# PSUM tag assignment for the query-broadcast tile and for the last prefix-table step in the steady-state phase of a fused GAT + GCN residual-norm kernel

A Trainium2 kernel in Tile, reviewed for correctness before it was run.

## The reference

~~~python
import numpy as np
import jax
import jax.numpy as jnp
def _softmax(x, axis=-1):
    return jax.nn.softmax(x, axis=axis)
def _gelu(x):
    return jax.nn.gelu(x, approximate=True)
def _silu(x):
    return jax.nn.silu(x)
def _sigmoid(x):
    return jax.nn.sigmoid(x)
def _layernorm(x, axis=-1, eps=1e-5):
    m = jnp.mean(x, axis=axis, keepdims=True)
    v = jnp.var(x, axis=axis, keepdims=True)
    return (x - m) / jnp.sqrt(v + eps)
def _scatter_add(tgt, idx, src, axis=0):
    return tgt.at[idx].add(src)
def _segment_sum(src, seg, n):
    return jax.ops.segment_sum(src, seg, n)
kernel_name = 'mk_adj_resnorm_d2_adj_1024_38a92d'
def setup_inputs(seed: int = 0):
    np.random.seed(seed)
    _w = jnp.asarray
    def _rec_inputs():
        import jax
        import jax.numpy as jnp
        _gk = jax.random.key(seed)
        x = -0.0003929 + 0.9999 * jax.random.normal(jax.random.fold_in(_gk, 1), (32, 512, 1024), jnp.float32)
        _w = (1.0 + jnp.arange(512, dtype=jnp.float32)) ** -0.5
        _w = _w / _w.mean()
        _pij = jnp.clip(0.0625 * _w[:, None] * _w[None, :], 0.0, 1.0)
        _a = jax.random.uniform(jax.random.fold_in(_gk, 2), (512, 512)) < _pij
        _a = jnp.logical_or(_a, jnp.swapaxes(_a, -1, -2))
        _a = jnp.logical_or(_a, jnp.eye(512, dtype=bool))
        _af = _a.astype(jnp.float32)
        _af = _af * jax.random.uniform(jax.random.fold_in(_gk, 3), (512, 512), jnp.float32, 0.05, 0.198159)
        adj = _af
        return x, adj
    x, adj = _rec_inputs()
    def _L0_gnn_setup():
        import jax, jax.numpy as jnp
        import numpy as np
        NEG_SLOPE = 0.01
        key = jax.random.key(seed)
        k1, k2, k3, k4, k5 = jax.random.split(key, 5)
        B, C, N, O = (32, 512, 1024, 512)
        x = jax.random.normal(k1, (B, C, N), dtype=jnp.float32)
        wq = jax.random.normal(k2, (C,), dtype=jnp.float32) * (1.0 / np.sqrt(C))
        wk = jax.random.normal(k3, (C,), dtype=jnp.float32) * (1.0 / np.sqrt(C))
        wm = jax.random.normal(k4, (O, C), dtype=jnp.float32) * (1.0 / np.sqrt(C))
        bm = jax.random.normal(k5, (O,), dtype=jnp.float32) * 0.01
        return {'x': x, 'wq': wq, 'wk': wk, 'wm': wm, 'bm': bm}
    _L0_gnn_all = _L0_gnn_setup()
    _L0_gnn_in = {k: v for k, v in _L0_gnn_all.items() if k in ('wq', 'wk', 'bm', )}
    del _L0_gnn_all
    def _L1_gnn_setup():
        import jax, jax.numpy as jnp
        import numpy as np
        DIM = 199
        K_HOP = 3
        def _khop_support(n, k):
            A = np.eye(n, dtype=np.float64)
            idx = np.arange(n)
            A[idx, (idx + 1) % n] = 1.0
            A[(idx + 1) % n, idx] = 1.0
            S = np.linalg.matrix_power(A, k)
            return (S > 0).astype(np.float32)
        key = jax.random.key(seed)
        kx, kk = jax.random.split(key)
        batch, n, f = (256, DIM, 1024)
        x = jax.random.normal(kx, (batch, n, f), dtype=jnp.float32)
        support = jnp.asarray(_khop_support(n, K_HOP))
        limit = float(np.sqrt(6.0 / (n + n)))
        kernel = jax.random.uniform(kk, (n, n), minval=-limit, maxval=limit, dtype=jnp.float32)
        bias = jnp.zeros((f,), dtype=jnp.float32)
        return {'x': x, 'support': support, 'kernel': kernel, 'bias': bias}
    _L1_gnn_all = _L1_gnn_setup()
    _L1_gnn_in = {k: v for k, v in _L1_gnn_all.items() if k in ('bias', )}
    del _L1_gnn_all
    return {
        "x": x,
        "adj": adj,
        "L0_gnn_wq": _L0_gnn_in["wq"],
        "L0_gnn_wk": _L0_gnn_in["wk"],
        "L0_gnn_bm": _L0_gnn_in["bm"],
        "L1_gnn_bias": _L1_gnn_in["bias"],
    }
def reference(x, adj, L0_gnn_wq, L0_gnn_wk, L0_gnn_bm, L1_gnn_bias):
    import jax
    import jax.numpy as jnp
    def _L0_gnn_ref(x, wq, wk, wm, bm):
        import jax, jax.numpy as jnp
        import numpy as np
        NEG_SLOPE = 0.01
        q = jnp.einsum('c,bcn->bn', wq, x)
        k = jnp.einsum('c,bcn->bn', wk, x)
        scores = q[:, None, :] + k[:, :, None]
        scores = jnp.where(scores > 0, scores, NEG_SLOPE * scores)
        att = jax.nn.softmax(scores, axis=-1)
        agg = jnp.einsum('bcn,bmn->bcm', x, att)
        out = jnp.einsum('oc,bcm->bom', wm, agg) + bm[None, :, None]
        return jax.nn.relu(out)
    def _L1_gnn_ref(x, support, kernel, bias):
        import jax, jax.numpy as jnp
        import numpy as np
        DIM = 199
        K_HOP = 3
        def _khop_support(n, k):
            A = np.eye(n, dtype=np.float64)
            idx = np.arange(n)
            A[idx, (idx + 1) % n] = 1.0
            A[(idx + 1) % n, idx] = 1.0
            S = np.linalg.matrix_power(A, k)
            return (S > 0).astype(np.float32)
        W = support * kernel
        out = jnp.einsum('bnf,nm->bmf', x, W)
        out = out + bias
        return out
    x = _layernorm(x + _L0_gnn_ref(x, L0_gnn_wq, L0_gnn_wk, adj, L0_gnn_bm), axis=-1)
    x = _layernorm(x + _L1_gnn_ref(x, adj, adj, L1_gnn_bias), axis=-1)
    return x
~~~

## The kernel before

This version deadlocked:

~~~text
DeadlockException: Deadlock detected!
Tile oB_0_1042 (needed by I-1043, InstMatmult from kernel.py::550) is waiting for a slot of tag 'B' of pool 'ps' (bufs=1); all of that tag's slots are held by qb_2_993.
If the tiles on a line above must be live at the same time, raise bufs= for their tag or give some of them another tag.
  line 987, in kernel: with _tile.TileContext(nc) as tc:
~~~

~~~python
from contextlib import ExitStack
import concourse.bass as bass
import concourse.tile as tile
from concourse import mybir
from concourse.masks import make_identity
from concourse._compat import with_exitstack
F32 = mybir.dt.float32
BF16 = mybir.dt.bfloat16
I8 = mybir.dt.int8
U32 = mybir.dt.uint32
AF = mybir.ActivationFunctionType
ALU = mybir.AluOpType
AX = mybir.AxisListType
NEG_SLOPE = 0.01
EPS = 1e-5
TINY = 2.0**-126
FAR = -1e30
@with_exitstack
def gat_gcn_resnorm_kernel(
    ctx: ExitStack,
    tc: tile.TileContext,
    x: bass.AP,
    adj: bass.AP,
    wq: bass.AP,
    wk: bass.AP,
    bm: bass.AP,
    bias: bass.AP,
    out: bass.AP,
):
    nc = tc.nc
    P = 128
    B, C, N = x.shape
    CT = C // P
    NT = N // P
    H = 512
    NH = N // H
    CE = C // 2 + 1
    ZW = C + 2
    ZB = ZW + 1
    SC = 32.0
    G = P // 2
    RH = 60
    R = 2 * RH
    NB = N // R + 1
    LAST = N - (NB - 1) * R
    TL = 48
    NS = 2 * ((NB - 1) * RH + TL)
    const = ctx.enter_context(tc.tile_pool(name="const", bufs=1))
    tpool = ctx.enter_context(tc.tile_pool(name="tpool", bufs=2))
    small = ctx.enter_context(tc.tile_pool(name="small", bufs=3))
    single = ctx.enter_context(tc.tile_pool(name="single", bufs=1))
    ps = ctx.enter_context(tc.tile_pool(name="ps", bufs=1, space=bass.MemoryType.PSUM))
    dram = ctx.enter_context(tc.tile_pool(name="dram", bufs=1, space=bass.MemoryType.DRAM))
    ident = const.tile([P, P], F32, name="ident")
    make_identity(nc, ident)
    mhalf = const.tile([P, 1], F32, name="mhalf")
    nc.vector.memset(mhalf, -0.5)
    adj_sb = const.tile([P, CT, C], F32, name="adj_sb")
    nc.sync.dma_start(out=adj_sb, in_=adj.rearrange("(r p) c -> p r c", p=P))
    xall = const.tile([P, 3, CT, N], F32, name="x")
    yall = const.tile([P, CT, N], F32, name="y")
    vall = const.tile([P, CT, N], F32, name="v")
    vec = vall[0 : 3 * CT, CT - 1, 0:P]
    for i, a in enumerate((wq, wk, bm)):
        nc.scalar.dma_start(
            out=vec[i * CT : (i + 1) * CT, :], in_=a.rearrange("(t p) -> t p", p=P)
        )
    nbm = const.tile([P, CT], F32, name="nbm")
    seeds = const.tile([P, 2, H], BF16, name="seeds")
    nc.vector.memset(seeds, 0.0)
    ones = const.tile([P, 1], BF16, name="ones")
    nc.vector.memset(ones, 1.0)
    tri = const.tile([P, 2, G], F32, name="tri")
    nc.vector.memset(tri, 1.0)
    for half in range(2):
        p0 = half * G
        nc.gpsimd.affine_select(
            out=tri[p0 : p0 + G, 0, :], in_=tri[p0 : p0 + G, 0, :], pattern=[[-2, G]],
            compare_op=ALU.is_ge, fill=0.0, base=half * RH, channel_multiplier=1,
        )
        nc.gpsimd.affine_select(
            out=tri[p0 : p0 + G, 1, :], in_=tri[p0 : p0 + G, 1, :], pattern=[[2, G]],
            compare_op=ALU.is_ge, fill=0.0, base=-2 - half * RH, channel_multiplier=-1,
        )
    nc.vector.memset(tri[:, :, 0:1], 1.0)
    for row, i in ((0, 0), (G, 1)):
        nc.vector.memset(tri[row : row + 1, i, :], 1.0)
        nc.vector.memset(tri[row : row + 1, 1 - i, :], 0.0)
    el = const.tile([P, 2], F32, name="el")
    nc.vector.memset(el[:, 0:1], 1.0)
    nc.vector.memset(el[:, 1:2], NEG_SLOPE)
    nc.vector.memset(el[0:1, :], 0.0)
    nc.vector.memset(el[G : G + 1, :], 0.0)
    nel = const.tile([P, 2], F32, name="nel")
    nc.vector.tensor_scalar(nel, el, -1.0, None, ALU.mult)
    first = const.tile([P, 2 * N - P], BF16, name="first")
    nc.vector.memset(first, TINY)
    nc.gpsimd.affine_select(
        out=first, in_=first, pattern=[[-1, 2 * N - P]], compare_op=ALU.is_ge,
        fill=0.0, base=N - P - 1, channel_multiplier=1,
    )
    zrow = const.tile([P, NT, ZW], F32, name="zrow")
    zs = const.tile([P, NB, ZB], F32, name="zs")
    nc.vector.memset(zs, 0.0)
    nc.vector.memset(zs[:, :, 0:1], FAR)
    nc.vector.memset(zs[:, :, C + 1 : ZW], 1.0)
    for row in (0, G):
        nc.vector.memset(zs[row : row + 1, :, C + 1 : ZW], 0.0)
    xs, vs = {}, {}
    for b in range(B):
        xs[b] = xall[:, b % 3]
        vs[b] = vall if b < B - 2 else xall[:, (b - 1) % 3]
    def load(b, ct):
        nc.sync.dma_start(out=xs[b][:, ct, :], in_=x[b, ct * P : (ct + 1) * P, :])
    for b in range(3):
        for ct in range(CT):
            load(b, ct)
        if b == 1:
            nc.sync.dma_start(out=yall[:, 0], in_=bias.partition_broadcast(P))
    tdb = [dram.tile([3 * NS, ZW], F32, name=f"td{i}", tag=f"td{i}") for i in range(2)]
    for td in tdb:
        nc.sync.dma_start(
            out=td.rearrange("(s u) c -> s u c", u=3)[N:NS, 0, :], in_=zs[P + N - NS : P, 0, 0:ZW]
        )
        odd = td.rearrange("(s w u) c -> s w (u c)", w=2, u=3)
        for r in range(0, NS // 2, P):
            n = min(P, NS // 2 - r)
            nc.sync.dma_start(
                out=odd[r : r + n, 1, ZW : 3 * ZW].rearrange("p (j c) -> p j c", j=2),
                in_=zs[0:n, 0:2, 0:ZW],
            )
    wb = const.tile([P, 7, CT // 2, CE], F32, name="wb")
    w1 = adj_sb
    left, right = slice(0, CE), slice(CE, ZW)
    def bank(tag, shape, name):
        return ps.tile(shape, F32, name=name, tag=tag)
    def turn_weights():
        pt = bank("T", [P, N], "pt_v")
        nc.tensor.transpose(pt[:, 0 : 3 * CT], vec, ident[0 : 3 * CT, 0 : 3 * CT])
        for i in range(2):
            nc.vector.tensor_copy(wb[:, 2 * i + 1, :, 0], pt[:, 2 * i : 2 * i + 2])
            nc.vector.tensor_copy(wb[:, 2 * i, :, CE - 1], pt[:, CT + 2 * i : CT + 2 * i + 2])
        nc.vector.tensor_scalar(nbm, pt[:, 2 * CT : 3 * CT], -1.0, None, ALU.mult)
        for ct in (2, 3, 0, 1):
            pt = bank("ABCT"[ct], [P, C], f"pt_{ct}")
            for ot in range(CT):
                nc.tensor.transpose(
                    pt[:, ot * P : (ot + 1) * P], adj_sb[:, ot, ct * P : (ct + 1) * P], ident
                )
            i = 2 * (ct // 2)
            nc.vector.tensor_copy(wb[:, i, ct % 2, 0 : CE - 1], pt[:, C // 2 : C])
            nc.scalar.copy(wb[:, i + 1, ct % 2, 1:CE], pt[:, 0 : C // 2])
        for to, of, less in ((4, 1, 0), (5, 3, 4), (6, 2, 5), (1, 3, 1)):
            nc.vector.tensor_tensor(wb[:, to], wb[:, of], wb[:, less], ALU.subtract)
    def seed_bias():
        part = yall[:, 1, 0:H].bitcast(BF16)
        b0 = yall[:, 0]
        nc.vector.tensor_tensor(b0[:, H:N], b0[:, H:N], b0[:, 0:H], ALU.subtract)
        for i, row in enumerate((0, 32, 64)):
            nc.vector.tensor_copy(part, b0)
            nc.vector.tensor_copy(
                seeds[row : row + 1].rearrange("p h c -> p (h c)"), part[row : row + 1]
            )
            if i < 2:
                nc.vector.tensor_tensor(b0, b0, part, ALU.subtract)
    lo, hi = slice(0, H), slice(H, N)
    C2 = C // 2
    ws = const.tile([P, 3, CT // 2, C2], F32, name="ws")
    a11, a12 = w1[:, 0 : CT // 2, 0:C2], w1[:, CT // 2 : CT, 0:C2]
    a21, a22 = w1[:, 0 : CT // 2, C2:C], w1[:, CT // 2 : CT, C2:C]
    def square_weights():
        nc.vector.scalar_tensor_tensor(w1, adj_sb, SC, adj_sb, ALU.mult, ALU.mult)
        for ct in range(CT):
            w = w1[:, ct, ct * P : (ct + 1) * P]
            nc.vector.scalar_tensor_tensor(w, ident, SC, w, ALU.mult, ALU.add)
        nc.vector.tensor_tensor(ws[:, 0], a21, a22, ALU.add)
        nc.vector.tensor_tensor(ws[:, 1], ws[:, 0], a11, ALU.subtract)
        nc.vector.tensor_tensor(ws[:, 2], a12, ws[:, 1], ALU.subtract)
        nc.vector.tensor_tensor(a21, a11, a21, ALU.subtract)
    quarters = {
        "A11": a11, "A12": a12, "A22": a22,
        "S1": ws[:, 0], "S2": ws[:, 1], "S3": a21, "S4": ws[:, 2],
    }
    lq = const.tile([P, 2 * NB * G], F32, name="lq")
    lw = lq.rearrange("p (k g) -> p k g", g=G)
    rows = const.tile([P, NT, 3 * ZW], F32, name="rows")
    info = {}
    ranks = {}
    due = {}
    us = {}
    ops = {}
    zps = {}
    tabs = {}
    tds = {}
    mixes = {}
    bws = {}
    qbs = {}
    junks = {}
    tops = {}
    halves = {
        "P1": ("A11", 0, "A"), "P2": ("A12", 2, "C"), "P3": ("S4", 3, "B"), "P4": ("A22", 6, "A"),
        "P5": ("S1", 4, "B"), "P6": ("S2", 5, "A"), "P7": ("S3", 1, "A"),
    }
    order = [
        (g, f"P{p}", i)
        for g, p in (
            (0, 2), (0, 1), (0, 5), (0, 6), (0, 3), (0, 7), (1, 2), (0, 4),
            (1, 5), (1, 1), (1, 3), (1, 6), (1, 7), (1, 4),
        )
        for i in range(2)
    ]
    NP = len(order)
    Q = 2 * P
    def side(b, g, name):
        xb = xs[b]
        if name[0] == "A":
            c, n = (int(i) - 1 for i in name[1:])
            n, c = c, n
            return xb[:, 2 * c : 2 * c + 2, n * H + g * Q : n * H + (g + 1) * Q]
        i = int(name[1]) - 1
        if g == 1 and b > 2:
            return rows[:, i, :].rearrange("p (u c) -> p u c", u=3)[:, 0:3:2, 0:Q]
        of = vall if g == 1 else yall
        return of[:, 2:4, i * Q : (i + 1) * Q]
    def mix(b, g, *some, by=nc.vector):
        for i in some:
            of, op, more = {
                1: ("A21", ALU.add, "A22"), 2: ("S1", ALU.subtract, "A11"),
                3: ("A11", ALU.subtract, "A21"), 4: ("A12", ALU.subtract, "S2"),
            }[i]
            by.tensor_tensor(side(b, g, f"S{i}"), side(b, g, of), side(b, g, more), op)
    def project(b, i, j=None):
        for g, name, m in order[i : i + 1 if j is None else j]:
            a, w, at = halves[name]
            first = name in ("P1", "P2", "P5")
            if first and m == 0:
                zps[g, at] = bank(at, [P, 2, H], f"zp_{at}_{b}_{g}")
            for c in range(2):
                nc.tensor.matmul(
                    zps[g, at][:, m, 0:CE],
                    side(b, g, a)[:, c, m * P : (m + 1) * P],
                    wb[:, w, c, :],
                    start=first and c == 0,
                    stop=c == 1,
                    skip_group_check=not first,
                )
    def keep(b, g, *some):
        for what in some:
            at, half, n, seen = {
                "p1": ("A", right, 0, False), "p5": ("B", left, 4, False),
                "u2": ("A", left, 0, False), "11": ("C", right, 0, True),
                "12": ("B", left, 0, True), "22": ("A", left, 4, True), "21": ("A", right, 4, False),
            }[what]
            to = zrow[:, n + 2 * g : n + 2 * g + 2, half]
            of = zps[g, at][:, :, 0:CE]
            if seen:
                nc.vector.tensor_tensor(to, of, to, ALU.add)
            else:
                nc.scalar.copy(to, of)
    def peak(b):
        tops[b] = small.tile([P, 1], F32, name=f"q8_{b}", tag="q8")
        nc.vector.tensor_reduce(tops[b], zrow[:, :, 0], AX.X, ALU.max)
        info[b] = small.tile([P, NT], F32, name=f"kc_{b}", tag="kc")
    def ends(b):
        nc.vector.tensor_copy(info[b][1], zrow[:, :, C + 1])
        nc.vector.memset(zrow[:, :, C + 1], 1.0)
    def spread(b, to="lq"):
        qb = bank("B", [P, N], f"qb_{b}")
        for nt in range(NT):
            nc.tensor.transpose(
                qb[:, nt * P : (nt + 1) * P], zrow[:, nt, 0:1].to_broadcast([P, P]), ident
            )
        mx = bank("C", [P, N], f"mx_{b}")
        nc.tensor.transpose(mx[:, 0:P], tops.pop(b).to_broadcast([P, P]), ident)
        qmax = small.tile([P, 1], F32, name=f"qmax_{b}", tag="qmax")
        bw = small.tile([P, 2], F32, name=f"bw_{b}", tag="bw")
        nc.vector.tensor_reduce(qmax, mx[:, 0:P], AX.X, ALU.max)
        nc.vector.tensor_scalar(bw, nel, qmax, None, ALU.mult)
        if to == "v":
            qs = vall[:, b, :]
            nc.scalar.copy(qs, qb)
            qb = qs
        else:
            qs = lq[:, 0:N]
            nc.scalar.copy(qs, qb)
        td = tdb[b % 2]
        rank = single.tile([P, NT], F32, name=f"rank_{b}", tag="rank")
        ranki = single.tile([P, NT], U32, name=f"ranki_{b}", tag="ranki")
        sgn = single.tile([P, NT], F32, name=f"sgn_{b}", tag="sgn")
        ranks[b] = (rank, ranki)
        tds[b] = td
        bws[b] = bw
        info[b] = (qs, info[b], sgn, qmax)
        qbs[b] = qb
        junk = yall[:, 1] if b < 2 else tpool.tile([P, ZW], F32, name=f"junk_{b}", tag="ts")
        junks[b] = junk.bitcast(I8)
    def place(b, *some, turned=None):
        rank, ranki = ranks[b]
        qs = qbs[b]
        for nt in some:
            o = N - P - nt * P
            lt = junks[b][:, 0:N]
            nc.vector.scalar_tensor_tensor(
                lt, qs, zrow[:, nt, 0:1], first[:, o : o + N],
                ALU.subtract, ALU.is_lt, accum_out=rank[:, nt : nt + 1],
            )
        if turned is None:
            turned = some
        if not turned:
            return
        n0, n1 = turned[0], turned[-1] + 1
        nc.vector.tensor_scalar(ranki[:, n0:n1], rank[:, n0:n1], 3.0, None, ALU.mult)
    def send(b, nt):
        td, ranki = tds[b], ranks[b][1]
        sc = nc.gpsimd.indirect_dma_start(
            out=td[:, :],
            out_offset=bass.IndirectOffsetOnAxis(ap=ranki[:, nt : nt + 1], axis=0),
            in_=zrow[:, nt, :],
            in_offset=None,
            bounds_check=3 * N - 3,
            oob_is_err=False,
        )
        tc.declare_no_dep(sc.ins, group=f"sc_{b}", reason="ranks are distinct")
        tc.add_to_no_dep_group(f"sc_{b}", sc.ins)
    def count(b, nt):
        qs, kc, sgn, qmax = info[b]
        sg = junks[b][:, N : 2 * N]
        nc.scalar.activation(
            sg, qs, AF.Sign, bias=kc[:, nt : nt + 1], accum_out=sgn[:, nt : nt + 1]
        )
    def share(b):
        qs, kc, sgn, qmax = info[b]
        half = single.tile([P, NT], U32, name=f"half_{b}", tag="half")
        nc.vector.tensor_scalar(half, sgn, -0.25, 0.25 * N - 0.25, ALU.mult, ALU.add)
        idx = single.tile([P, NT], U32, name=f"idx_{b}", tag="idx")
        nc.vector.tensor_scalar(idx, half, 2.0, None, ALU.mult)
        t = single.tile([P, 2, NT], F32, name=f"tk_{b}", tag="tk")
        nc.vector.tensor_scalar(t[:, 0, :], kc, qmax, 0.0, ALU.add, ALU.min)
        nc.vector.tensor_scalar(t[:, 1, :], kc, qmax, 0.0, ALU.add, ALU.max)
        tl = single.tile([P, NT], F32, name=f"tl_{b}", tag="tl")
        nc.vector.scalar_tensor_tensor(tl, t[:, 0, :], NEG_SLOPE, t[:, 1, :], ALU.mult, ALU.add)
        ac = single.tile([P, NT, 3], F32, name=f"ac_{b}", tag="ac")
        nc.scalar.activation(ac[:, :, 1], t[:, 0, :], AF.Exp, scale=1.0 - NEG_SLOPE)
        nc.scalar.activation(ac[:, :, 2], t[:, 1, :], AF.Exp, scale=NEG_SLOPE - 1.0)
        info[b] = (idx, ac, kc, tl)
    def fetch(b):
        zd = tds[b].rearrange("(s u) c -> s u c", u=3)
        full = zd[0 : (NB - 1) * R, 0, :].rearrange("(j q p) c -> q p j c", q=2, p=RH)
        for half in range(2):
            r = (NB - 1) * R + half * RH
            n = min(RH, N - r)
            nc.sync.dma_start(
                out=zs[half * G + 1 : half * G + 1 + n, NB - 1, 0:ZW], in_=zd[r : r + n, 0, :]
            )
        for j0, j1 in ((0, 2), (NB - 2, NB - 1), (2, NB - 2)):
            for half in range(2):
                nc.sync.dma_start(
                    out=zs[half * G + 1 : half * G + 1 + RH, j0:j1, 0:ZW],
                    in_=full[half, :, j0:j1, :],
                )
    def weigh(b, part, by=nc.vector):
        bw = bws[b]
        if part == 0:
            w = single.tile([P, 2, NB], F32, name=f"w_{b}", tag="w")
            tabs[b] = w
        w = tabs[b]
        some = ((NB - 2, NB), (0, 2)) if part == 0 else ((0, NB - 2), (2, NB))
        for i, (j0, j1) in enumerate(some):
            nc.scalar.activation(
                w[:, i, j0:j1], zs[:, j0:j1, 0], AF.Exp,
                bias=bw[:, i : i + 1], scale=el[:, i : i + 1],
            )
        for i, (j0, j1) in enumerate(some):
            if part == 1:
                j0, j1 = max(j0, 1), min(j1, NB - 1)
            k = j0 - 1 if i == 0 else NB - 1 + j0
            by.tensor_tensor(
                lw[:, k : k + j1 - j0],
                tri[:, i, :].unsqueeze(1).to_broadcast([P, j1 - j0, G]),
                w[:, i, j0:j1].unsqueeze(2).to_broadcast([P, j1 - j0, G]),
                ALU.mult,
            )
        if part == 1:
            ends = w.rearrange("p i j -> p (i j)")[:, 0 : 2 * NB : 2 * NB - 1]
            nc.vector.tensor_tensor(
                lw[:, 2 * NB - 2 :], tri, ends.unsqueeze(2).to_broadcast([P, 2, G]), ALU.mult
            )
    def table(b, step, by=nc.gpsimd, on=None):
        td = tds[b].rearrange("(s w u) c -> s w u c", w=2, u=3)
        tp = bank("T", [P, 2, H], f"tp_{b}_{step}")
        js = (NB - 1 - step, step)
        ks = (js[0] - 1 if js[0] else 2 * NB - 2, 2 * NB - 1 if js[1] == NB - 1 else NB - 1 + js[1])
        for h in range(2):
            for i, j in enumerate(js):
                nc.tensor.matmul(
                    tp[i * G : (i + 1) * G, h, 0:CE], lw[:, ks[i], :],
                    zs[:, j, 1 + h * CE : 1 + (h + 1) * CE], start=True, stop=True,
                )
        if step < NB // 2:
            ts = tpool.tile([P, ZW], F32, name=f"ts_{b}_{step}", tag="ts")
        else:
            ts = zs[:, NB - 1 - step if step < NB - 1 else NB // 2 + 1, 1:ZB]
        nc.scalar.copy(ts.rearrange("p (h c) -> p h c", h=2), tp[:, :, 0:CE])
        for i, j in enumerate(js):
            to = j - 1 + 2 * i
            if 0 <= to < NB and i == 0:
                by.tensor_copy(zs[0:1, to, 1:ZW], ts[0:1, 0 : ZW - 1])
            elif 0 <= to < NB and on is not None:
                on.tensor_copy(zs[G : G + 1, to, 1:ZW], ts[G : G + 1, 0 : ZW - 1])
            elif 0 <= to < NB:
                nc.scalar.copy(zs[G : G + 1, to, 1:ZW], ts[G : G + 1, 0 : ZW - 1])
        for i, j in enumerate(js):
            n = RH if j < NB - 1 else TL
            nc.sync.dma_start(
                out=td[j * RH : j * RH + n, 0, 1 + i, 1:ZW],
                in_=ts[i * G + 1 : i * G + 1 + n, 0 : ZW - 1],
            )
    def pick(b, mt):
        idx = info[b][0]
        nc.gpsimd.indirect_dma_start(
            out=rows[:, mt, :],
            out_offset=None,
            in_=tds[b].rearrange("(s u) c -> s (u c)", u=3),
            in_offset=bass.IndirectOffsetOnAxis(ap=idx[:, mt : mt + 1], axis=0),
            bounds_check=N,
            oob_is_err=False,
        )
    def own(b, k0=0, k1=NT):
        idx, ac, kc, tl = info[b]
        if k0 == 0:
            g = rows.rearrange("p k (u c) -> p k u c", u=3)
            ra = single.tile([P, NT, 3], F32, name=f"ra_{b}", tag="ra")
            mixes[b] = (g, ra)
        g, ra = mixes[b]
        n, ks = k1 - k0, slice(k0, k1)
        t = single.tile([P, NT], F32, name=f"s_{b}_{k0}", tag="s")[:, 0:n]
        nc.vector.tensor_tensor(t, g[:, ks, 0, 0], kc[:, ks], ALU.add)
        nc.vector.scalar_tensor_tensor(t, t, NEG_SLOPE, t, ALU.mult, ALU.max)
        nc.vector.tensor_tensor(t, t, tl[:, ks], ALU.subtract)
        nc.scalar.activation(ac[:, ks, 0], t, AF.Exp)
    def norm(b, k0=0, k1=NT):
        idx, ac, kc, tl = info[b]
        g, ra = mixes[b]
        n, ks = k1 - k0, slice(k0, k1)
        den = single.tile([P, NT], F32, name=f"den_{b}_{k0}", tag="den")[:, 0:n]
        nc.vector.tensor_tensor(ra[:, ks], g[:, ks, :, C + 1], ac[:, ks], ALU.mult)
        nc.vector.tensor_reduce(den, ra[:, ks], AX.X, ALU.add)
        nc.vector.reciprocal(den, den)
        nc.vector.tensor_tensor(
            ra[:, ks], ac[:, ks], den.unsqueeze(2).to_broadcast([P, n, 3]), ALU.mult
        )
    def shares(b, k0=0, k1=NT):
        own(b, k0, k1)
        norm(b, k0, k1)
    def scale(b, some):
        g, ra = mixes[b]
        for k in some:
            u = g[:, k, 1, 1 : C + 1]
            nc.scalar.activation(u, u, AF.Copy, scale=ra[:, k, 1:2])
    def gain(b, some):
        g, ra = mixes[b]
        for i in (2, 0):
            for k in some:
                u = g[:, k, 1, 1 : C + 1]
                nc.vector.scalar_tensor_tensor(
                    u, g[:, k, i, 1 : C + 1], ra[:, k, i : i + 1], u, ALU.mult, ALU.add
                )
        for k in some:
            us.setdefault(b, []).append(g[:, k, 1, 1 : C + 1])
    def stats(key, t):
        who = "_".join(str(i) for i in key)
        st = small.tile([P, NH, 6], F32, name=f"st_{who}", tag="st")
        for h in range(NH):
            nc.vector.bn_stats(st[:, h, :], t[:, h * H : (h + 1) * H])
        mv = small.tile([P, 2], F32, name=f"mv_{who}", tag="mv", bufs=4)
        nc.vector.bn_aggr(mv, st)
        due[key] = [t, mv]
    def root(*key):
        mv = due[key][1]
        rs = small.tile([P, 1], F32, name="rs_" + "_".join(str(i) for i in key), tag="rs", bufs=4)
        nc.gpsimd.tensor_scalar(rs, mv[:, 1:2], EPS, None, ALU.add)
        nc.gpsimd.tensor_tensor(rs, rs, mhalf, ALU.pow)
        due[key].append(rs)
    def shift(*key):
        t, mv, rs = due[key]
        nb = small.tile([P, 1], F32, name="nb_" + "_".join(str(i) for i in key), tag="nb")
        nc.vector.scalar_tensor_tensor(nb, mv[:, 0:1], -1.0, rs, ALU.mult, ALU.mult)
        due[key].append(nb)
    def apply(*key, by=None):
        t, mv, rs, nb = due.pop(key)
        if by is None:
            nc.scalar.activation(t, t, AF.Identity, bias=nb, scale=rs)
        else:
            by.tensor_scalar(t, t, rs, nb, ALU.mult, ALU.add)
    def turn(b, ot, at="C"):
        ub = us[b]
        op = bank(at, [P, N], f"op_{b}_{ot}")
        for mt in range(NT):
            nc.tensor.transpose(
                op[:, mt * P : (mt + 1) * P], ub[mt][:, ot * P : (ot + 1) * P], ident
            )
        tops[b, ot] = op
    def add(b, ot):
        sm = small.tile([P, 1], F32, name=f"sm_{b}_{ot}", tag="sm", bufs=2)
        nc.vector.scalar_tensor_tensor(
            yall[:, ot], tops.pop((b, ot)), nbm[:, ot : ot + 1], xs[b][:, ot], ALU.max, ALU.add,
            accum_out=sm,
        )
        due[0, b, ot] = sm
    def settle(b, ot):
        sm = due[0, b, ot]
        nm, sq, r = (
            small.tile([P, 1], F32, name=f"{i}_{b}_{ot}", tag=i) for i in ("nm", "sq", "r")
        )
        nc.scalar.activation(nm, sm, AF.Copy, scale=-1.0 / N)
        nc.scalar.activation(xs[b][:, ot], yall[:, ot], AF.Square, bias=nm, accum_out=sq)
        nc.gpsimd.tensor_scalar(r, sq, N * EPS, None, ALU.add)
        nc.gpsimd.tensor_tensor(r, r, mhalf, ALU.pow)
        due[0, b, ot] = nm, r
    def finish(b, ot):
        nm, r = due.pop((0, b, ot))
        nb = small.tile([P, 1], F32, name=f"nb_{b}_{ot}", tag="nb0", bufs=2)
        nc.scalar.activation(nb, nm, AF.Copy, scale=r)
        nc.scalar.activation(yall[:, ot], yall[:, ot], AF.Identity, bias=nb, scale=r)
    y1, y2 = yall[:, 0 : CT // 2], yall[:, CT // 2 : CT]
    parts = {
        "Y11": y1[:, :, lo], "Y12": y1[:, :, hi], "Y21": y2[:, :, lo], "Y22": y2[:, :, hi],
        "T3": y1[:, :, hi], "T4": y1[:, :, lo],
    }
    def part(b, name):
        if name in parts:
            return parts[name]
        i = int(name[1]) - 1
        if b < B - 2:
            u = rows[:, 5 + i, :].rearrange("p (u c) -> p u c", u=3)
            return u[:, 0:3:2, 0:H]
        return vall[:, i, :].rearrange("p (a f) -> p a f", f=H)
    def sums(b, *some):
        for name in some:
            of, less = {
                "T1": ("Y12", "Y11"), "T2": ("Y22", "T1"), "T3": ("Y22", "Y12"), "T4": ("Y21", "T2"),
            }[name]
            nc.vector.tensor_tensor(part(b, name), part(b, of), part(b, less), ALU.subtract)
    def layer1(b):
        v = vs[b]
        row = {"u": slice(0, CT // 2), "v": slice(CT // 2, CT)}
        def seed(at):
            o = ops[b, at] = bank(at, [P, 2, H], f"o{at}_{b}")
            for m in range(2):
                nc.tensor.matmul(o[:, m, :], ones.to_broadcast([P, P]), seeds[:, "AB".index(at), :], start=True, stop=True)
        def make(w, y, at, m, some=range(CT // 2)):
            first = at == "C"
            if first and m == 0:
                ops[b, at] = bank(at, [P, 2, H], f"o{at}_{b}")
            for a in some:
                nc.tensor.matmul(
                    ops[b, at][:, m, :], quarters[w][:, a, m * P : (m + 1) * P],
                    part(b, y)[:, a, :], start=first and a == 0, stop=a == CT // 2 - 1,
                    skip_group_check=not first,
                )
        def read(at, of, half, seen, m=None):
            to, o = v[:, row[of], half], ops[b, at]
            if m is not None:
                to, o = to[:, m, :], o[:, m, :]
            if seen:
                nc.vector.tensor_tensor(to, o, to, ALU.add)
            else:
                nc.scalar.copy(to, o)
        mul = []
        for of in (
            ("A11", "Y11", "A"), ("S1", "T1", "B"), ("S2", "T2", "A"), ("A12", "Y21", "C"),
            ("S3", "T3", "A"), ("S4", "Y22", "B"), ("A22", "T4", "A"),
        ):
            for m in range(2):
                mul.append(lambda *some, of=(*of, m): make(*of, *some))
        what = {
            "p1": ("A", "u", lo, False), "p5": ("B", "v", hi, False), "u2": ("A", "u", hi, False),
            "12": ("B", "u", hi, True), "22": ("A", "v", hi, True), "11": ("C", "u", lo, True),
            "21": ("A", "v", lo, False),
        }
        return seed, mul, lambda name, m=None: read(*what[name], m)
    def stats1(b, *some):
        for mt in some:
            stats((1, b, mt), vs[b][:, mt])
    def roots(b, *some):
        for mt in some:
            root(1, b, mt)
    def ready(b, *some):
        for mt in some:
            shift(1, b, mt)
        for mt in some:
            apply(1, b, mt)
            store(b, mt)
    def store(b, mt):
        nc.sync.dma_start(out=out[b, mt * P : (mt + 1) * P, :], in_=vs[b][:, mt])
    names = ("p1", "p5", "u2", "11", "22", "12", "21")
    def rest(b, after):
        seed, mul, read = layer1(b)
        seed("A")
        for i in range(len(mul)):
            if i == 2:
                seed("B")
            mul[i]()
            if i == 0:
                finish(b, CT - 1)
                sums(b, "T2")
            if b == B - 1 and i > 5:
                read(names[i // 2], i % 2)
            elif i % 2:
                read(names[i // 2])
            if i == 2:
                sums(b, "T3")
            if i == 3:
                sums(b, "T4")
            after(i)
    def last(b):
        parted = {}
        def half(mt, h):
            if mt not in parted:
                parted[mt] = small.tile([P, NH, 6], F32, name=f"st_1_{b}_{mt}", tag="st")
            nc.vector.bn_stats(parted[mt][:, h, :], vs[b][:, mt, h * H : (h + 1) * H])
        def whole(mt):
            half(mt, 0)
            mv = small.tile([P, 2], F32, name=f"mv_1_{b}_{mt}", tag="mv", bufs=4)
            nc.vector.bn_aggr(mv, parted[mt])
            due[1, b, mt] = [vs[b][:, mt], mv]
            root(1, b, mt)
        def done(mt):
            shift(1, b, mt)
            t, mv, rs, nb = due.pop((1, b, mt))
            nc.scalar.activation(t[:, lo], t[:, lo], AF.Identity, bias=nb, scale=rs)
            nc.vector.tensor_scalar(t[:, hi], t[:, hi], rs, nb, ALU.mult, ALU.add)
            for some in (lo, hi):
                nc.sync.dma_start(out=out[b, mt * P : (mt + 1) * P, some], in_=t[:, some])
        def after(i):
            if i in (5, 7):
                ready(b - 1, i - 5, i - 4)
            if i in (3, 5):
                stats1(b - 1, i - 3, i - 2)
                roots(b - 1, i - 3, i - 2)
            if i in (8, 9):
                half(i - 6, 1)
            if i in (10, 11):
                stats1(b, i - 10)
                roots(b, i - 10)
            if i in (12, 13):
                whole(i - 10)
            if i == 12:
                ready(b, 0, 1)
        rest(b, after)
        done(2)
        done(3)
    def phase(s, mid, new, old):
        seed, mul, read = layer1(s)
        more = new + 1 < B
        def rank(*some):
            for nt in some:
                place(new, nt, turned=(nt - 1, nt) if nt % 2 else ())
                if nt == 0:
                    ends(new)
                count(new, nt)
        finish(s, CT - 1)
        seed("A")
        table(mid, NB - 1)
        mul[0]()
        mul[1]()
        pick(mid, 0)
        pick(mid, 1)
        rank(0)
        read("p1")
        seed("B")
        mul[2]()
        mul[3]()
        rank(1)
        send(new, 0)
        send(new, 1)
        pick(mid, 2)
        pick(mid, 3)
        sums(s, "T2")
        rank(2)
        read("p5")
        mul[4]()
        mul[5]()
        rank(3)
        send(new, 2)
        send(new, 3)
        if new < B - 1:
            pick(mid, 4)
        sums(s, "T4")
        read("u2")
        mul[6]()
        mul[7]()
        rank(4)
        sums(s, "T3")
        rank(5)
        send(new, 4)
        send(new, 5)
        if new < B - 1:
            pick(mid, 5)
        read("11")
        mul[8]()
        mul[9]()
        rank(6)
        rank(7)
        send(new, 6)
        send(new, 7)
        if new < B - 1:
            pick(mid, 6)
            pick(mid, 7)
        fetch(new)
        if more:
            mix(new + 1, 0, 1, 2)
        read("22")
        mul[10]()
        mul[11]()
        shares(mid, 0, NT // 2)
        scale(mid, range(NT // 2))
        read("12")
        mul[12]()
        mul[13]()
        if more:
            mix(new + 1, 0, 4, 3)
        gain(mid, (0, 1))
        read("21")
        gain(mid, (2, 3))
    kept = {
        3: (0, "p1", "11"), 5: (0, "p5"), 7: (0, "u2"), 9: (0, "12"), 11: (0, "22"), 15: (0, "21"),
        17: (1, "p5"), 19: (1, "p1", "11"), 21: (1, "12"), 23: (1, "u2"), 25: (1, "22"), 27: (1, "21"),
    }
    kept[21], kept[23] = (), (1, "u2", "12")
    def whole(b, before={}, after={}):
        mix(b, 0, 1, 2, 4, 3)
        mix(b, 1, 1, 2, 4, 3)
        for i in range(NP):
            for f in before.get(i, ()):
                f()
            project(b, i)
            if kept.get(i):
                keep(b, *kept[i])
            for f in after.get(i, ()):
                f()
    def begin():
        turn_weights()
        whole(0)
        square_weights()
        peak(0)
        spread(0, "v")
        ends(0)
        for some in ((0,), (1, 2), (3, 4), (5, 6), (7,)):
            place(0, *some)
            for nt in some:
                send(0, nt)
        fetch(0)
        seed_bias()
        whole(
            1,
            before={
                21: (lambda: weigh(0, 0),),
                24: (lambda: table(0, 0),),
                26: (lambda: table(0, 1), lambda: weigh(0, 1)),
            },
            after={
                i: (lambda z=z: count(0, z),) for z, i in enumerate((3, 7, 10, 14, 17, 21))
            },
        )
        peak(1)
        spread(1, "v")
        ends(1)
        def pair(nt):
            place(1, nt, nt + 1)
            send(1, nt)
            send(1, nt + 1)
        def gather():
            for mt in range(NT // 2):
                pick(0, mt)
            fetch(1)
            for mt in range(NT // 2, NT):
                pick(0, mt)
        whole(
            2,
            before={
                0: (lambda: pair(0), lambda: table(0, 2), lambda: count(0, 6)),
                2: (lambda: pair(4), lambda: table(0, 3), lambda: count(0, 7)),
                4: (lambda: pair(2), lambda: table(0, 4), lambda: share(0)),
                5: (lambda: pair(6), lambda: table(0, 5)),
                7: (lambda: table(0, 6),),
                9: (lambda: table(0, 7),),
                11: (lambda: table(0, 8),),
                12: (gather,),
                13: (lambda: count(1, 0), lambda: count(1, 1)),
                16: (lambda: count(1, 2), lambda: count(1, 3)),
                19: (lambda: count(1, 4), lambda: count(1, 5)),
                23: (lambda: count(1, 6), lambda: count(1, 7), lambda: weigh(1, 0)),
                25: (lambda: table(1, 0),),
                27: (lambda: table(1, 1),),
            },
        )
    def opening():
        shares(0, 0, NT // 2)
        scale(0, range(NT // 2))
        weigh(1, 1)
        gain(0, (0, 1))
        table(1, 2)
        gain(0, (2, 3))
        table(1, 3)
        peak(2)
        shares(0, NT // 2, NT)
        scale(0, range(NT // 2, NT))
        gain(0, range(NT // 2, NT))
        share(1)
        for ot in range(CT):
            turn(0, ot, "CA"[ot % 2])
            table(1, 4 + ot)
            add(0, ot)
            settle(0, ot)
            if ot > 0:
                finish(0, ot - 1)
            if ot == CT - 1:
                sums(0, "T1")
            load(3, ot)
        spread(2)
        phase(0, 1, 2, None)
    def slot(s):
        new, mid, old = s + 2, s + 1, s - 1
        def step(i, j=None):
            for i in range(i, i + 1 if j is None else j):
                project(new, i)
                if kept.get(i):
                    keep(new, *kept[i])
        step(0, 2)
        stats1(old, 0)
        step(2, 4)
        shares(s, NT // 2, NT)
        scale(s, (4, 5))
        step(4, 6)
        stats1(old, 1)
        roots(old, 0, 1)
        scale(s, (6, 7))
        mix(new, 1, 1, 2)
        step(6, 8)
        gain(s, (4, 5))
        step(8, 10)
        mix(new, 1, 4, 3)
        gain(s, (6, 7))
        step(10, 12)
        stats1(old, 2)
        weigh(mid, 0)
        step(12, 16)
        stats1(old, 3)
        roots(old, 2, 3)
        weigh(mid, 1)
        step(16, 18)
        table(mid, 0)
        step(18, 20)
        for mt in (0, 1):
            shift(1, old, mt)
            apply(1, old, mt, by=nc.vector)
            store(old, mt)
        table(mid, 1)
        step(20, 22)
        table(mid, 2)
        share(mid)
        step(22, 24)
        table(mid, 3)
        for mt in (2, 3):
            shift(1, old, mt)
            apply(1, old, mt, by=nc.vector)
            store(old, mt)
        turn(s, 0)
        add(s, 0)
        settle(s, 0)
        step(24)
        table(mid, 4)
        turn(s, 1)
        add(s, 1)
        settle(s, 1)
        finish(s, 0)
        step(25)
        table(mid, 5)
        turn(s, 2)
        add(s, 2)
        settle(s, 2)
        finish(s, 1)
        step(26)
        table(mid, 6)
        peak(new)
        step(27)
        turn(s, 3)
        add(s, 3)
        settle(s, 3)
        finish(s, 2)
        sums(s, "T1")
        table(mid, 7)
        if new + 1 < B:
            for ot in range(CT):
                load(new + 1, ot)
        spread(new)
        phase(s, mid, new, old)
    def end():
        s, mid, old = B - 2, B - 1, B - 3
        weigh(mid, 0, by=nc.gpsimd)
        for mt in range(NT // 2, NT):
            pick(s, mt)
        stats1(old, 0, 1)
        table(mid, 0, by=nc.vector)
        roots(old, 0, 1)
        table(mid, 1, by=nc.vector)
        weigh(mid, 1)
        table(mid, 2, by=nc.vector)
        stats1(old, 2)
        ready(old, 0)
        table(mid, 3, by=nc.vector)
        roots(old, 2)
        stats1(old, 3)
        ready(old, 1)
        table(mid, 4, by=nc.vector)
        roots(old, 3)
        ready(old, 2)
        shares(s, NT // 2, NT)
        scale(s, (4, 5))
        table(mid, 5)
        ready(old, 3)
        share(mid)
        gain(s, (4, 5))
        scale(s, (6, 7))
        table(mid, 6)
        gain(s, (6, 7))
        table(mid, 7)
        turn(s, 0, "A")
        turn(s, 1, "B")
        table(mid, NB - 1)
        turn(s, 2, "C")
        turn(s, 3, "A")
        some = {1: (0, 1), 2: (2, 3, 4), 3: (5, 6, 7)}
        for ot in range(CT):
            add(s, ot)
            settle(s, ot)
            if ot > 0:
                finish(s, ot - 1)
            if ot == CT - 1:
                sums(s, "T1")
            for mt in some.get(ot, ()):
                pick(mid, mt)
        def after(i):
            if i in (3, 9):
                k = (i - 3) * 2 // 3
                shares(mid, k, k + NT // 2)
                scale(mid, range(k, k + NT // 2))
            if i in (5, 7):
                gain(mid, (i - 5, i - 4))
            if i == 9:
                gain(mid, range(NT // 2, NT))
        rest(s, after)
        for ot in range(CT):
            turn(mid, ot, "TCBA"[ot])
        for ot in range(CT):
            add(mid, ot)
            settle(mid, ot)
            if ot > 0:
                finish(mid, ot - 1)
            if ot == CT - 1:
                sums(mid, "T1")
        last(mid)
    with tc.manual_schedule():
        begin()
        opening()
        for s in range(1, B - 2):
            slot(s)
        end()
_INS = ["x", "adj", "L0_gnn_wq", "L0_gnn_wk", "L0_gnn_bm", "L1_gnn_bias"]
_OUTS = [((32, 512, 1024), "float32")]
def kernel(**inputs):
    import numpy as _np
    import concourse.bacc as _bacc
    import concourse.tile as _tile
    from concourse import mybir as _mybir
    from concourse.bass_utils import run_bass_kernel_spmd as _run
    nc = _bacc.Bacc("TRN2", target_bir_lowering=False, num_devices=1)
    arrays, args = {}, []
    for name in _INS:
        a = _np.ascontiguousarray(inputs[name])
        arrays[f"in_{name}_dram"] = a
        args.append(nc.dram_tensor(f"in_{name}_dram", a.shape, _mybir.dt.from_np(a.dtype), kind="ExternalInput").ap())
    for i, (shape, dtype) in enumerate(_OUTS):
        dt = _mybir.dt.from_np(_np.dtype(dtype))
        args.append(nc.dram_tensor(f"out_{i}_dram", shape, dt, kind="ExternalOutput").ap())
    with _tile.TileContext(nc) as tc:
        gat_gcn_resnorm_kernel(tc, *args)
    r = _run(nc, [arrays], core_ids=[0])
    got = tuple(r.results[0][f"out_{i}_dram"] for i in range(len(_OUTS)))
    return got[0]
~~~

## The change

In the steady state the ranking step reads the broadcast query row straight from PSUM throughout a phase, while the second layer's Winograd products need accumulators A, B and C in that phase. The change puts the broadcast tile under tag T whenever it stays in PSUM, leaving B for the layer-1 accumulator. The one prefix-table step inside the phase, which used T, takes a new `at` argument and borrows C before the layer's C product starts. The start-up path, which copies the broadcast into `vall`, keeps tag B.

~~~diff
--- before.py
+++ after.py
@@ -264,9 +264,9 @@
     def ends(b):
         nc.vector.tensor_copy(info[b][1], zrow[:, :, C + 1])
         nc.vector.memset(zrow[:, :, C + 1], 1.0)
     def spread(b, to="lq"):
-        qb = bank("B", [P, N], f"qb_{b}")
+        qb = bank("B" if to == "v" else "T", [P, N], f"qb_{b}")
         for nt in range(NT):
             nc.tensor.transpose(
                 qb[:, nt * P : (nt + 1) * P], zrow[:, nt, 0:1].to_broadcast([P, P]), ident
             )
@@ -384,11 +384,11 @@
             ends = w.rearrange("p i j -> p (i j)")[:, 0 : 2 * NB : 2 * NB - 1]
             nc.vector.tensor_tensor(
                 lw[:, 2 * NB - 2 :], tri, ends.unsqueeze(2).to_broadcast([P, 2, G]), ALU.mult
             )
-    def table(b, step, by=nc.gpsimd, on=None):
+    def table(b, step, by=nc.gpsimd, on=None, at="T"):
         td = tds[b].rearrange("(s w u) c -> s w u c", w=2, u=3)
-        tp = bank("T", [P, 2, H], f"tp_{b}_{step}")
+        tp = bank(at, [P, 2, H], f"tp_{b}_{step}")
         js = (NB - 1 - step, step)
         ks = (js[0] - 1 if js[0] else 2 * NB - 2, 2 * NB - 1 if js[1] == NB - 1 else NB - 1 + js[1])
         for h in range(2):
             for i, j in enumerate(js):
@@ -660,9 +660,9 @@
                     ends(new)
                 count(new, nt)
         finish(s, CT - 1)
         seed("A")
-        table(mid, NB - 1)
+        table(mid, NB - 1, at="C")
         mul[0]()
         mul[1]()
         pick(mid, 0)
         pick(mid, 1)
~~~

## The check

The check is the build for the chip, then a run in the instruction-level simulator with its race detector on. The run must end, and the outputs must be finite and agree with the reference within bounds. The ways it can end:

A. it passes
B. a data race: two accesses to the same memory (SBUF, PSUM or DRAM) that nothing orders, a PSUM bank conflict among them
C. a semaphore race: a wait that different increments can meet, or an increment or clear that is not ordered with a wait and can change what the wait sees
D. deadlock or hang: instructions wait on each other for ever, whether the build finds the cycle, the simulator stops, or the run times out
E. NaN or inf turns up in an output or on the way
F. wrong values: finite, but they differ from the reference by more than the check allows
G. a read of memory that was never written or still holds another tile's data, or an access out of bounds
H. the build refuses the kernel: no space, an operand or instruction that the hardware rules do not allow, or a check of the builder such as low-precision accumulation
I. the chip stops the program with an error

## The review, before the run

PSUM has four tags with `bufs=1`. The largest tile of each tag is `[P, N]` or `[P, 2, H]` fp32, which is 4 KiB or two banks, so the eight banks are full. Every tag must be traced in code order.

**T.** `spread(new)` first writes `qb` after `table(mid, 7)`, whose `nc.scalar.copy(ts...)` is already issued. `qb` is read by one ScalarE copy and by `place(new, 0..7)`, ending at `rank(7)`. The only other T user in a phase was `table(mid, NB - 1)`, which is now on C. The next T tile is `table(mid, 0)` in the following `slot`, or in `end`, after `rank(7)`. Safe.

**C.** `mx` is released by the `qmax` reduce. `tp_{mid}_8` follows and is released by its ScalarE copy. `oC` is first written at `mul[6]`, after that copy, and "11" reads it before the next slot's P2. No engine has to pass a later instruction to free C.

**B.** `seed("B")` follows the last B read of `project` ("12", at index 23). `qb` no longer sits there. The old cycle is gone: PE waited at `seed("B")`, while `rank(6)` and `rank(7)` sat behind DVE's `read("11")`.

**A.** `seed("A")` follows "21" of `project` at index 27, or `add(0, 3)` in `opening`. Safe.

**`lq` overlap.** `spread` overwrites `lq[:, 0:N]`, which is weight blocks k = 0..15 of 64 columns. With NB = 9, step 8 has `js = (0, 8)` and `ks = (16, 17)`, columns 1024..1151, untouched. Step 7 uses k = 0 and 15 and is issued earlier. `weigh` rewrites `lq` only after the `count` calls.

**`zs` at step 8.** `ts` is `zs[:, 5]`, consumed by steps 3 and 5. No carry is written, because `to` is -1 and 9. `fetch(new)` comes later and is tracked by Tile.

**Bank conflicts.** The ScalarE copy and DVE `place` both read `qb`. Tile serialises same-bank accesses by two engines within a tensor. PE meanwhile writes A, B and C, which are other banks. `place` has one PSUM tensor input, which is legal.

**Accumulation flags.** Each `m` or `h` half has its own bank. Table matmuls write partitions 0–63 and 64–127, so their quadrants differ and each is start/stop. `oC` starts afresh at `a == 0`. The seeds set the bits that A and B accumulate on.

**SBUF slots after the old stopping point.** `junk_b` and `ts` share a tag with two slots, and step 8 takes none. `kc` needs at most three; `mv` and `rs` need four and have `bufs=4`. `sgn`, `idx`, `ac` and `ra` are each last read before the next batch's first write. In `last`, `st` needs three.

**Uninitialised reads.** `qb` is written over all 1024 columns, only `mx[:, 0:P]` is read, and `tp[:, :, 0:CE]` is written on all 128 partitions.

**Numerics.** The Winograd sums close in both layers. U3 + P5 gives block 22, U2 + P5 + P3 gives 12, and the negated T4 gives 21 by addition. Bias seeds lo and hi−lo cancel correctly. `r` carries 1/√N = 1/32, matched by `SC = 32`. Moving `qb` changes no value.

**DRAM.** `send(new)` and `pick(mid)` use opposite `tdb` entries. Batch `new-2` finished its picks in the earlier phase.

**Least trust.** In `end`, `turn(s, 3, "A")` is written before `add(s, 0)`, which frees the A tile of `turn(s, 0, "A")`. If slots were granted in strict whole-program order, this would block. With order kept per engine, DVE reaches `add(s, 0)` needing only earlier PE work, so it resolves. The earlier build stopped before reaching this code.

Chances: A 73%, B 5%, C 1%, D 10%, E 2%, F 5%, G 2%, H 1%, I 1%.

Forecast: A

## The result

The version produced NaN or inf.

~~~text
NonfiniteError: td0_133 has 256 nan elements, 0.12970168612191957% of the runs that the gather moves
~~~

## The repair

A later version passed the same check. Against the failing version:

~~~diff
--- before.py
+++ after.py
@@ -125,6 +125,10 @@
         odd = td.rearrange("(s w u) c -> s w (u c)", w=2, u=3)
         for r in range(0, NS // 2, P):
             n = min(P, NS // 2 - r)
+            nc.sync.dma_start(
+                out=odd[r : r + n, 0, ZW : 3 * ZW].rearrange("p (j c) -> p j c", j=2)[:, :, 0:1],
+                in_=zs[0:n, 0:2, 1:2],
+            )
             nc.sync.dma_start(
                 out=odd[r : r + n, 1, ZW : 3 * ZW].rearrange("p (j c) -> p j c", j=2),
                 in_=zs[0:n, 0:2, 0:ZW],
~~~

## Why

The fault lies in the DRAM table `td`. It is untouched by the change, and it became visible only once the build got past the slot deadlock.

**Layout.** `NB = N // R + 1` is 9 and `NS = 2 * ((NB - 1) * RH + TL)` is 2 × 528 = 1056. Each `td` is `[3 * NS, ZW]`, which is 1056 records of three sub-rows `u`, each `ZW` = 514 elements long. The gather `pick` views it as `"(s u) c -> s (u c)"`, so each index moves a whole record of 3 × 514 = 1542 elements. Its index is `2 * half`, always an even record.

**Who writes an even record.**
- `u = 0`: `send` writes all 514 columns at row `3 * rank`. The tail `[N:NS, 0, :]` is filled during setup.
- `u = 1` and `u = 2`: only `table` writes them, through `out=td[j * RH : j * RH + n, 0, 1 + i, 1:ZW]`. Steps 0 to 8 cover every `j` for both `i`, so all 528 even records are reached, but the columns start at 1.
- The setup fill `odd[r : r + n, 1, ZW : 3 * ZW]` has `w = 1`, so it covers odd records only.

Column 0 of `u = 1` and `u = 2` in every even record is therefore never written. In the simulator it holds NaN.

**The count.** One gather takes 128 records, one per partition. Two holes in each give 256 NaN elements. The gather moves 128 × 1542 = 197376 elements, and 256 / 197376 is 0.129702%. Both numbers agree with the message. The first `pick` in code order is `pick(0, mt)` with `mt = 0`, in `gather` of `begin`. It reads `tdb[0]`, created as `td{i}` with `i = 0`, which fits `td0_133`. The exact count also indicates that the rest of the gathered records held no NaN.

**The repair.** It adds one DMA inside the existing setup loop. `odd[r : r + n, 0, ZW : 3 * ZW]`, split with `j=2` and cut to `[:, :, 0:1]`, is exactly column 0 of `u = 1, 2` in even records. Four trips of 128 and one of 16 cover all 528, for both `tdb` entries. The source `zs[0:n, 0:2, 1:2]` is 0.0, because `zs` was cleared and only columns 0 and `C + 1` were set afterwards. Neither `send` nor `table` writes those bytes later, so one fill serves all batches.

The read of unwritten DRAM is really removed. No output depended on it, however. `own` reads `g[:, ks, 0, 0]`, `norm` reads column `C + 1`, `scale` and `gain` read `1 : C + 1`. The scratch uses of `rows` through `side` and `part` are written before they are read. For the result itself, the repair satisfies the check without changing any value used.

The retagging of T, B and C is not altered by the repair, and a later version with it passed. The evidence does not show why the odd records are filled whole. A gather of only the needed columns is another conceivable remedy, not run.

## On a chip

By the code, the stray words would do no harm on a chip: the gather would carry whatever DRAM held into column 0 of `u = 1` and `u = 2` of `rows`, and no instruction reads those places before overwriting them. This rests on the code alone. The objection comes from the simulator, which fills unwritten memory with NaN and checks what the gather moves.

## The review in hindsight

The review missed the fault and gave E 2%. The step that fell short, though each of its statements holds, is "**Uninitialised reads.** `qb` is written over all 1024 columns, only `mx[:, 0:P]` is read, and `tp[:, :, 0:CE]` is written on all 128 partitions." It stopped at the PSUM tiles near the change.

For `td` the review checked which entry each batch uses and that earlier picks are finished. Whether the gathered records were fully written was not examined. Setting `1:ZW` in `table` beside `"(s u) c -> s (u c)"` in `pick`, and noticing that the `odd` fill uses `w` index 1 while `idx` is even, would have shown two unwritten elements per even record.

The old version had stopped in the build, so no run of it had exercised any data path. The review extended its slot check beyond the old stopping point, but its check of initialisation did not reach the DRAM table in the start-up code before that point, where the first `pick` stands. Its tracing of the tags was sound: the build passed and a later version kept the tags. Its least-trusted place, `turn(s, 3, "A")` in `end`, did not stop the build.

## What to carry to other kernels

When the previous version failed in the build, it gives no evidence about what happens at run time, so the data paths far from the edit need the same scrutiny as the edit. For every gather, list the bytes one index moves and subtract what each writer and each fill covers, by records as well as by columns; a record assembled from partial writes such as `1:ZW` easily leaves a hole. Padding that no arithmetic reads still has to be written if a checked transfer moves it.
